# A change to a kernel

A Trainium2 kernel in raw Bass. Each change is traced through the code before it is run; then its result is given, and at the end why.

## The inputs

From the reference program:

~~~python
kernel_name = 'mk_perceiver_d2_seqx_r4_e1a62c'
~~~

The reference program's inputs, by name, type and shape:

~~~text
x: float32 [32, 32, 512]
ctx_512: float32 [32, 257, 128]
L0_xattn_Wq: float32 [2048, 512]
L0_xattn_w_kc_q: float32 [16, 128, 384]
L0_xattn_w_kc_kv: float32 [16, 128, 128]
L0_xattn_W_qr: float32 [16, 384, 64]
L0_xattn_W_kr: float32 [16, 128, 64]
L0_xattn_Wo: float32 [512, 2048]
L0_attn_Wq: float32 [512, 512]
L0_attn_bq: float32 [512]
L0_attn_Wk: float32 [512, 64]
L0_attn_bk: float32 [64]
L0_attn_Wv: float32 [512, 64]
L0_attn_bv: float32 [64]
L0_attn_Wo: float32 [512, 512]
L0_attn_bo: float32 [512]
L0_ffn_SU_ug: float32 [512]
L0_ffn_SU_dp: float32 [2048]
L0_ffn_Wscale_ug: float32 [4096]
L0_ffn_Wscale_dp: float32 [512]
L0_ffn_W_up: float32 [2048, 512]
L0_ffn_W_gate: float32 [2048, 512]
L0_ffn_W_down: float32 [512, 2048]
L1_xattn_Wq: float32 [2048, 512]
L1_xattn_w_kc_q: float32 [16, 128, 384]
L1_xattn_w_kc_kv: float32 [16, 128, 128]
L1_xattn_W_qr: float32 [16, 384, 64]
L1_xattn_W_kr: float32 [16, 128, 64]
L1_xattn_Wo: float32 [512, 2048]
L1_attn_w_qkv: float32 [512, 1536]
L1_attn_w_out: float32 [512, 512]
L1_attn_q_gamma: float32 [32]
L1_attn_k_gamma: float32 [32]
L1_ffn_gate_weight: float32 [32, 512]
L1_ffn_gate_up_proj: float32 [32, 384, 512]
L1_ffn_down_proj: float32 [32, 512, 192]
L1_ffn_layer_alpha: float32 []
~~~

## The kernel

This version passes the check below. Parts that the changes do not touch are left out, as marked.

~~~python
from contextlib import ExitStack
import numpy as np
import concourse.bass as bass
from concourse import mybir
ALU = mybir.AluOpType
ACT = mybir.ActivationFunctionType
F32 = mybir.dt.float32
F32R = mybir.dt.float32r
U32 = mybir.dt.uint32
AX_X = mybir.AxisListType.X
P = 128
BANK = 512
B, S, D = 32, 32, 512
TOK = B * S
NT = TOK // P
BPT = P // S
KD = D // P
L, DC = 257, 128
LC = (L - 1) // P
XH, XK, DCQ, RR = 16, 128, 384, 64
QC = DCQ // P
AH, DH = 16, 32
HPT = P // DH
AT = AH // HPT
KVH = 2
INTER = 2048
FC = INTER // P
NE, EI, TOPK, TAU = 32, 192, 8, 0.05
E2 = EI - P
NEG = -1e30
L0_PACK = {"wq": D, "kcq": QC * XK, "qr": QC * RR, "kr": DC}
L1_PACK = {"wq": KD * XK, "kcq": DCQ, "qr": DCQ + DCQ // 2, "kr": DC}
OUT_PACK = DC + D
OUT_HEADS = 4
SLOT = 2560
NSLOT = 3
def columns(pack):
    at, out = 0, {}
    for name, n in pack.items():
        out[name] = (at, at + n)
        at += n
    return out, at
class Engine:
    def __init__(self, sem):
        self.sem, self.count, self.steps = sem, 0, []
    def __call__(self, step, *after):
        self.count += 1
        self.steps.append((step, after, True))
        return (self.sem, self.count)
    def quiet(self, step, *after):
        self.steps.append((step, after, False))
    def now(self):
        return (self.sem, self.count)
    def emit(self, eng):
        reached = {}
        def wait(mark):
            if mark is None:
                return
            if isinstance(mark, list):
                for m in mark:
                    wait(m)
                return
            sem, value = mark
            if reached.get(id(sem), 0) < value:
                eng.wait_ge(sem, value)
                reached[id(sem)] = value
        for step, after, counted in self.steps:
# ... lines 68 to 73 left out
    def __init__(self, ap, sem=None):
        self.ap, self.sem, self.landed = ap, sem, 0
        self.marks, self.taken = [], False
    @property
    def free(self):
        return self.marks
    @free.setter
    def free(self, marks):
        self.marks, self.taken = marks, False
class Ring:
    def __init__(self, slots):
        self.slots, self.n = slots, 0
    def take(self):
        slot = self.slots[self.n % len(self.slots)]
        self.n += 1
        assert not slot.taken, "taken again before its readers are known"
        slot.taken = True
        return slot
def build_kernel(nc, d, out, last_phase=6):
    with ExitStack() as ctx:
        def sem(name):
            return ctx.enter_context(nc.semaphore(name))
        def keep(name, shape, dt=F32):
            return ctx.enter_context(nc.sbuf_tensor(name, shape, dt))
        pe, act, dve, pool, sp = (Engine(sem(f"s_{n}")) for n in ("pe", "act", "dve", "pool", "sp"))
        compute = (pe, act, dve, pool)
        def dma(slot, dst, src, *after, queue=None):
            slot.landed += 16
            (queue or sp).quiet(lambda e: e.dma_start(dst, src).then_inc(slot.sem, 16), *after)
            return (slot.sem, slot.landed)
        def barrier():
            marks = [q.now() for q in compute]
            for q in compute:
                q.quiet(None, marks)
            return marks
        def phase_start():
            marks = list(arena_left)
            ahead[:] = [normalise_tile(i) for i in range(2)]
            for q in compute:
                q.quiet(None, marks)
            return marks
        banks = ctx.enter_context(nc.psum_tensor("banks", [P, 8, BANK], F32))
        def psum(first, n=1):
            return banks[:, first:first + n, :].rearrange("p a n -> p (a n)")
# ... lines 118 to 128 left out
        combine_rows = nc.dram_tensor("combine_rows", (NE, TOK), F32, kind="Internal").ap()
        const = Slot(None, sem("s_const"))
        def load_weights(src, n):
            slot = wring.take()
            ready = dma(slot, slot.ap[:, 0:n], src[:, 0:n], list(slot.free))
            return slot, ready
# ... lines 135 to 146 left out
        def x_written(i, mark):
            x_ready[i] = mark if isinstance(mark, list) else [mark]
            if i == NT - 1:
                arena_left[:] = [q.now() for q in compute]
            m1 = dve(lambda e: e.bn_stats(stats[:, i, :], x[:, i, :]), x_ready[i])
            m2 = dve(lambda e: e.bn_aggr(moments[:, i, :], stats[:, i, :]), m1)
            m3 = dve(lambda e: e.tensor_scalar(rstd[:, i:i + 1], moments[:, i, 1:2], 1e-5, None, ALU.add), m2)
            rstd_ready[i] = pool(lambda e: e.tensor_tensor(rstd[:, i:i + 1], rstd[:, i:i + 1], power[:, 0:1], ALU.pow),
                                 m3, power_set)
        def normalise_tile(i):
            buf = xn.take()
            return buf, dve(lambda e: e.tensor_scalar(buf.ap[:], x[:, i, :], moments[:, i, 0:1], rstd[:, i:i + 1],
                                                      ALU.subtract, ALU.mult), rstd_ready[i], list(buf.free))
# ... lines 160 to 172 left out
        def layernorm(sink):
            ready = []
            for i in range(NT):
                if i + 4 < NT and rstd_ready[i + 4] is None:
                    x_written(i + 4, x_ready[i + 4])
                if i + 2 < NT:
                    ahead.append(normalise_tile(i + 2))
                ready.append(turn_tile(i, ahead[i], sink))
            return ready
        def split(dst, src, after, hi_engine=None, lo_engine=None):
            hi_engine, lo_engine = hi_engine or act, lo_engine or dve
            copy = (lambda e: e.copy(dst[0], src)) if hi_engine is act else (lambda e: e.tensor_copy(dst[0], src))
            hi = hi_engine(copy, after)
            lo = lo_engine(lambda e: e.tensor_tensor(dst[1], src, dst[0], ALU.subtract), hi, after)
            return [hi, lo]
        def split_sink(dst):
            return lambda i, src, after: split(tuple(v[:, :, i * P:(i + 1) * P] for v in dst), src, after)
        def parts(w, m):
            return [(w[0], m[0]), (w[0], m[1]), (w[1], m[0])]
        def cut(pair, *index):
            return tuple(v[index] for v in pair)
        def mm_group(out_ap, pairs, after=()):
            for n, (w, m) in enumerate(pairs):
                step = lambda e, n=n, w=w, m=m: e.matmul(out_ap, w, m, start=n == 0, stop=n == len(pairs) - 1)
                if n < len(pairs) - 1:
                    pe.quiet(step, *(after if n == 0 else ()))
                else:
                    return pe(step, *(after if n == 0 else ()))
        def cross_attention(name, rope_q):
# ... lines 202 to 204 left out
            with ExitStack() as arena:
                def sb(n, shape, dt=F32):
                    return arena.enter_context(nc.sbuf_tensor(f"{name}_{n}", shape, dt))
                qT = sb("qT", [P, NT, XH, P])
                q_done = [[None, None] for _ in range(XH)]
                with ExitStack() as part:
                    def sbp(n, shape, dt=F32):
                        return part.enter_context(nc.sbuf_tensor(f"{name}_{n}", shape, dt))
# ... lines 213 to 216 left out
                    def tokens(k, t):
                        return cut(hT, slice(None), k, slice(t * BANK, (t + 1) * BANK))
                    def q_cols(h, t):
                        return qT[:, t * (NT // 2):(t + 1) * (NT // 2), h, :]
                    def tiles(ap):
                        return ap.rearrange("p (i n) -> p i n", n=P)
                    weights = {}
                    def fetch(h):
                        weights[h] = first_heads.pop(0) if first_heads else load_weights(d[f"{name}_heads"][h], width)
                    def w(h, key, rows=P):
                        a, b = cols[key]
                        return weights[h][0].ap[0:rows, a:b]
# ... lines 229 to 233 left out
                        def fold_1(h):
                            bank, dst = small.take(), t1.take()
                            kcq = w(h, "kcq").rearrange("p (c k) -> p c k", c=QC)
                            qr = w(h, "qr").rearrange("p (c r) -> p c r", c=QC)
                            m = mm_group(bank.ap[0:RR, 0:XK], [(qr[:, c, :], kcq[:, c, :]) for c in range(QC)],
                                         (list(bank.free), weights[h][1]))
                            T1[h] = (dst, act(lambda e: e.copy(dst.ap[:], bank.ap[0:RR, 0:XK]), m, list(dst.free)))
                            bank.free = [T1[h][1]]
                        def fold_2(h):
                            bank, dst = small.take(), t2.take()
                            src, ready = T1[h]
                            m = mm_group(bank.ap[:, 0:DC], [(src.ap[:], w(h, "kr", RR))], (list(bank.free), ready))
                            src.free = [m]
                            T2[h] = (dst, dve(lambda e: e.tensor_copy(dst.ap[:], bank.ap[:, 0:DC]), m, list(dst.free)))
                            bank.free = [T2[h][1]]
                        def fold_3(h):
                            bank, dst = small.take(), mq.take()
                            src, ready = T2[h]
                            for k in range(KD):
                                m = mm_group(bank.ap[:, k * P:(k + 1) * P], [(w(h, "wq")[:, k * P:(k + 1) * P], src.ap[:])],
                                             (list(bank.free), ready))
                            src.free = [m]
                            MQ[h] = (dst, split(cut(dst.ap, slice(None)), bank.ap, [m, list(dst.free)]))
                            bank.free = MQ[h][1]
# ... lines 258 to 283 left out
                    else:
# ... lines 285 to 288 left out
                        tabs_ready = dma(tabs, sinq[:].rearrange("p a n -> p (a n)"), d["sinq"], queue=act)
                        ubuf = Ring([Slot(sbp(f"u_{i}", [P, 2, QC, DC])) for i in range(2)])
                        qh = Ring([Slot(tuple(sbp(f"qh_{v}{i}", [P, BANK], F32R) for v in ("hi", "lo"))) for i in range(2)])
                        wsplit = Ring([Slot(tuple(sbp(f"ws_{v}{i}", [P, KD * XK + DCQ], F32R) for v in ("hi", "lo")))
                                       for i in range(2)])
                        WS = {}
                        def split_weights(h):
                            dst = wsplit.take()
                            WS[h] = (dst, split(cut(dst.ap, slice(None)), weights[h][0].ap[:, 0:KD * XK + DCQ],
                                                [weights[h][1], list(dst.free)], act, pool))
                        ybuf = Ring([Slot(sbp(f"y_{i}", [P, 2, BANK])) for i in range(4)])
                        U, QH, Y = {}, {}, {}
                        def fold_u(h):
                            dst = ubuf.take()
                            marks = []
                            for v in range(2):
                                bank = small.take()
                                for c in range(QC):
                                    at = c * P + v * (DCQ // 2)
                                    m = mm_group(bank.ap[:, c * P:(c + 1) * P],
                                                 [(w(h, "qr", RR)[:, at:at + P], w(h, "kr", RR))],
                                                 (list(bank.free), weights[h][1]))
                                marks.append(act(lambda e, v=v, bank=bank: e.copy(
                                    dst.ap[:, v, :, :].rearrange("p c n -> p (c n)"), bank.ap[:, 0:QC * P]), m, list(dst.free)))
                                bank.free = [marks[-1]]
                            U[h] = (dst, marks)
                        def query(h, t):
                            bank, dst = wide.take(), qh.take()
                            src, ready = WS[h]
                            m = mm_group(bank.ap, [p for k in range(KD) for p in parts(
                                cut(src.ap, slice(None), slice(k * XK, (k + 1) * XK)), tokens(k, t))],
                                         (list(bank.free), ready, h_ready))
                            QH[h, t] = (dst, split(cut(dst.ap, slice(None)), bank.ap, [m, list(dst.free)]))
                            bank.free = QH[h, t][1]
                        def widen(h, t, c):
                            bank, dst = wide.take(), ybuf.take()
                            src, ready = QH[h, t]
                            at = KD * XK + c * P
                            m = mm_group(bank.ap, parts(cut(WS[h][0].ap, slice(None), slice(at, at + P)),
                                                        cut(src.ap, slice(None))), (list(bank.free), ready))
                            src.free = [m]
                            if t == 1 and c == QC - 1:
                                WS[h][0].free = [m]
                            marks = []
                            for v, tab in enumerate((cosq, sinq)):
                                table = tab[:, c, :].rearrange("p (i s b) -> p i s b", i=1, b=1).to_broadcast([P, BANK // P, S, BPT])
                                marks.append(dve(lambda e, v=v, table=table: e.tensor_tensor(
                                    dst.ap[:, v, :].rearrange("p (i s b) -> p i s b", s=S, b=BPT),
# ... lines 337 to 341 left out
                        def narrow(h, t, c):
# ... lines 343 to 354 left out
                            if c == QC - 1:
                                q_done[h][t] = act(lambda e: e.copy(q_cols(h, t), tiles(bank.ap)), m)
                                bank.free = [q_done[h][t]]
                                if t == 1:
# ... lines 359 to 363 left out
                        LAG = 2
                        fetch(0)
                        split_weights(0)
                        h_ready = layernorm(split_sink(hT))
                        for s_, slot in zip(wide2.slots, ln_banks.slots):
                            s_.free = list(slot.free)
                        query(0, 0)
                        for n in range(len(items) + LAG):
                            if n < len(items):
                                h, t, c = items[n]
                                if c == 0 and t == 0:
                                    fold_u(h)
                                    if h + 1 < XH:
                                        fetch(h + 1)
                                        split_weights(h + 1)
                                if c == 1:
                                    nxt = (h, 1) if t == 0 else (h + 1, 0)
                                    if nxt[0] < XH:
                                        query(*nxt)
                                widen(h, t, c)
                            if n >= LAG:
                                narrow(*items[n - LAG])
                out_weights = [load_weights(d[f"{name}_out"][n], OUT_HEADS * OUT_PACK) for n in range(NSLOT)]
                last = barrier()
                wn = sb("wn", [P, XH, D])
                wn_done = []
                def fold_out(h, bank):
                    n = h // OUT_HEADS
                    if n == len(out_weights):
                        out_weights.append(load_weights(d[f"{name}_out"][n], OUT_HEADS * OUT_PACK))
                    slot, ready = out_weights[n]
                    at = (h % OUT_HEADS) * OUT_PACK
                    m = mm_group(bank.ap, [(slot.ap[:, at:at + DC], slot.ap[:, at + DC:at + OUT_PACK])],
                                 (list(bank.free), ready))
                    wn_done.append(act(lambda e: e.copy(wn[:, h, :], bank.ap), m))
                    bank.free = [wn_done[-1]]
                    slot.free = [m]
                craw = Ring([Slot(sb(f"craw{i}", [P, 3, DC]), sem(f"s_{name}_c{i}")) for i in range(2)])
                rot = sb("rot", [P, 3, DC])
                kv = Ring([Slot(sb(f"kv{i}", [P, 3, DC])) for i in range(5)])
                kvT = Ring([Slot(sb(f"kvT{i}", [P, LC * P + S])) for i in range(4)])
                prob = Ring([Slot(sb(f"prob{i}", [P, 4, LC * P])) for i in range(3)])
                pT = Ring([Slot(sb(f"pT{i}", [P, LC, BANK])) for i in range(2)])
                small4 = Ring([Slot(sb(f"small4_{i}", [P, 5, 4])) for i in range(4)])
                s_banks = Ring([Slot(psum(i)) for i in range(3)])
                t_banks = Ring([Slot(psum(4, 2))])
                c_bank = Slot(psum(6))
                k_bank = Slot(psum(7))
                o_bank = Slot(psum(3))
                KV, KT, PR, PT = {}, {}, {}, {}
                def of_batch(b, head=0, n=XH):
                    cols = qT[:, b // BPT, :, :].rearrange("p h n -> p (h n)")
                    return cols[:, head * P + b % BPT:(head + n) * P:BPT]
                rot_free = [None]
                def keys(b):
                    raw, dst = craw.take(), kv.take()
                    for c in range(LC):
                        dma(raw, raw.ap[:, c, :], d["ctx"][b, c * P:(c + 1) * P, :], list(raw.free), last)
                    ready = dma(raw, raw.ap[:, LC, :], d["ctx"][b, L - 1:L, :].to_broadcast([P, DC]))
                    hw = DC // 2
                    m1 = pool(lambda e: e.tensor_tensor(dst.ap[:], raw.ap[:], kcos[:], ALU.mult), ready, list(dst.free), const_ready)
                    m2 = pool(lambda e: e.tensor_tensor(rot[:, :, 0:hw], raw.ap[:, :, hw:DC], ksin[:, :, 0:hw], ALU.mult), rot_free[0])
                    m3 = pool(lambda e: e.tensor_tensor(rot[:, :, hw:DC], raw.ap[:, :, 0:hw], ksin[:, :, hw:DC], ALU.mult))
                    m4 = pool(lambda e: e.tensor_tensor(dst.ap[:], dst.ap[:], rot[:], ALU.add), m1, m2, m3)
                    raw.free = [m3]
                    rot_free[0] = m4
                    m5 = pool(lambda e: e.tensor_tensor(dst.ap[:, 0:LC, :], dst.ap[:, 0:LC, :],
                                                        dst.ap[:, LC:LC + 1, :].to_broadcast([P, LC, DC]), ALU.subtract), m4)
                    KV[b] = (dst, m5)
                def keys_T(b):
                    src, ready = KV[b]
                    dst = kvT.take()
                    for c in range(LC):
                        pe.quiet(lambda e, c=c: e.transpose(k_bank.ap[:, c * P:(c + 1) * P], src.ap[:, c, :], ident[:]),
                                 ready, list(k_bank.free))
                    m = pe(lambda e: e.transpose(k_bank.ap[:, LC * P:LC * P + S], src.ap[0:S, LC, :], ident[0:S, 0:S]))
                    done = act(lambda e: e.copy(dst.ap[:], k_bank.ap[:, 0:LC * P + S]), m, list(dst.free))
                    k_bank.free = [done]
                    KT[b] = (dst, done)
                def scores(b):
                    kt, ready = KT[b]
                    dst, small = prob.take(), small4.take()
                    mx, neg, sums, tail, rec = (small.ap[:, n, :] for n in range(5))
                    got = []
                    for g in range(2):
                        bank = s_banks.take()
                        for r in range(2):
                            m = mm_group(bank.ap[:, r * 256:(r + 1) * 256],
                                         [(of_batch(b, 8 * g + 4 * r, 4), kt.ap[:, 0:LC * P])], (list(bank.free), ready))
                        got.append((bank, dve(lambda e, g=g, bank=bank: e.tensor_reduce(
                            mx[:, 2 * g:2 * g + 2], bank.ap.rearrange("p (r n) -> p r n", r=2), AX_X, ALU.max),
                            m, list(small.free))))
                    m2 = dve(lambda e: e.tensor_scalar(neg, mx, -1.0, 0.0, ALU.mult, ALU.min), [m for _, m in got])
                    for r in range(4):
                        bank = got[r // 2][0]
                        m3 = act(lambda e, r=r, bank=bank: e.activation(
                            dst.ap[:, r, :], bank.ap[:, (r % 2) * 256:(r % 2 + 1) * 256], ACT.Exp, bias=neg[:, r:r + 1],
                            accum_out=sums[:, r:r + 1]), m2, list(dst.free))
                        if r % 2:
                            bank.free = [m3]
                    m4 = act(lambda e: e.activation(tail, neg, ACT.Exp))
                    m5 = dve(lambda e: e.tensor_tensor(sums, sums, tail, ALU.add), m4)
                    m6 = dve(lambda e: e.reciprocal(rec, sums), m5)
                    for r in range(4):
                        m7 = dve(lambda e, r=r: e.tensor_scalar(dst.ap[:, r, :], dst.ap[:, r, :], rec[:, r:r + 1], None, ALU.mult), m6)
                    small.free = [m7]
                    PR[b] = (dst, m7)
                def turn(b):
                    src, ready = PR[b]
                    bank, dst = t_banks.take(), pT.take()
                    for c in range(LC):
                        for r in range(4):
                            step = lambda e, c=c, r=r: e.transpose(bank.ap[:, c * BANK + r * P:c * BANK + (r + 1) * P],
                                                                   src.ap[:, r, c * P:(c + 1) * P], ident[:])
                            if r < 3:
                                pe.quiet(step, ready, list(bank.free))
                            else:
                                m = pe(step)
                        if c == 0:
                            d0 = act(lambda e: e.copy(dst.ap[:, 0, :], bank.ap[:, 0:BANK]), m, list(dst.free))
                        else:
                            d1 = dve(lambda e: e.tensor_copy(dst.ap[:, 1, :], bank.ap[:, BANK:2 * BANK]), m, list(dst.free))
                    src.free = [m]
                    bank.free = [d0, d1]
                    PT[b] = (dst, [d0, d1])
                ctx_done = {}
                def values(b):
                    src, ready = PT[b]
                    v, _ = KV[b]
                    kt, _ = KT[b]
                    m = mm_group(c_bank.ap, [(v.ap[:, c, :], src.ap[:, c, :]) for c in range(LC)], (list(c_bank.free), ready))
                    src.free = [m]
                    v.free = [m]
                    ctx_done[b] = dve(lambda e: e.tensor_scalar(
                        of_batch(b), c_bank.ap,
                        kt.ap[:, LC * P:LC * P + 1], None, ALU.add), m)
                    c_bank.free = [ctx_done[b]]
                    kt.free = [ctx_done[b]]
                def output(i, part):
                    for h in range(4 * part, 4 * part + 4):
                        step = lambda e, h=h: e.matmul(o_bank.ap, qT[:, i, h, :], wn[:, h, :], start=h == 0, stop=h == XH - 1)
                        waits = (list(o_bank.free) if h == 0 else None, ctx_done[i * BPT + BPT - 1], wn_done)
                        if h < XH - 1:
                            pe.quiet(step, *waits)
                        else:
                            m = pe(step, *waits)
                            done = dve(lambda e: e.tensor_tensor(x[:, i, :], x[:, i, :], o_bank.ap, ALU.add), m)
                            o_bank.free = [done]
                            x_written(i, done)
                LAG_TURN, LAG_VALUES = 2, 3
                FIRST = XH - (LAG_VALUES + BPT)
                keys(0)
                keys(1)
                for h in range(FIRST):
                    fold_out(h, (o_bank, c_bank)[h % 2])
                keys_T(0)
                for b in range(B + LAG_VALUES + BPT):
                    if b < B:
# ... lines 522 to 534 left out
        def self_attention(name, groups, normed):
# ... lines 536 to 540 left out
            with ExitStack() as arena:
                def sb(n, shape, dt=F32):
                    return arena.enter_context(nc.sbuf_tensor(f"{name}_{n}", shape, dt))
# ... lines 544 to 546 left out
                banks_o = ln_banks = Ring([Slot(psum(7))])
                hT = Ring([Slot(tuple(sb(f"hT_{v}{i}", [P, KD, P], F32R) for v in ("hi", "lo"))) for i in range(3)])
                H = {}
                NORM = dict(enumerate(ahead))
                def turn_input(i):
                    dst = hT.take()
                    def sink(i, src, after):
                        b_major = tuple(v[:, :, :].rearrange("p k (b s) -> p k b s", s=S) for v in dst.ap)
                        return split(b_major, src.rearrange("p k (s b) -> p k b s", s=S), [after, list(dst.free)])
                    H[i] = (dst, turn_tile(i, NORM[i], sink))
                turn_input(0)
# ... lines 558 to 568 left out
                else:
                    bias = {}
                    for key, n in (("bq", D), ("bk", kw), ("bv", vw), ("bo", D)):
                        bias[key] = sb(key, [P, n])
                        tabs_ready = dma(tabs, bias[key][:], d[f"{name}_{key}"].to_broadcast([P, n]))
                w_q, w_k, w_v = (tuple(sb(f"{key}_{v}", [P, KD, n], F32R) for v in ("hi", "lo"))
                                 for key, n in (("wq", D), ("wk", kw), ("wv", vw)))
                w_ready = []
                for dst, slot, ready, n in ((w_q, wq, wq_ready, D), (w_k, wk, wk_ready, kw), (w_v, wv, wv_ready, vw)):
                    w_ready.append(split(cut(dst, slice(None)), slot.ap[:, 0:KD * n].rearrange("p (k n) -> p k n", k=KD),
                                         [ready], act, pool if slot is wk else dve))
                    slot.free = w_ready[-1]
                if normed:
# ... lines 582 to 590 left out
                for r in (kbd, vbd):
                    for s_ in r.slots:
                        s_.free = [pool(lambda e, s_=s_: e.memset(s_.ap[:], 0.0))]
                qn = Ring([Slot(sb(f"qn{i}", [P, D])) for i in range(3)])
                kn = Ring([Slot(sb(f"kn{i}", [P, kw])) for i in range(3)])
# ... lines 596 to 607 left out
                Q, K, V, QT, KB, VB, PB, OB, EX, PTB, PJ = ({} for _ in range(11))
                heads = lambda ap: ap.rearrange("p (h d) -> p h d", d=DH)
                def head_norms(i, todo):
                    ss, rs = ([tiny[:, i, 2 * w + n, :] for w in range(2)] for n in range(2))
                    m, copied = {}, {}
                    for w, (src, dst, ready) in enumerate(todo):
                        m[w] = act(lambda e, w=w, src=src: e.activation(sq[w][:], src, ACT.Square), ready, sq_free[w])
                        copied[w] = act(lambda e, src=src, dst=dst: e.copy(dst.ap[:], src), ready, list(dst.free))
                    for w in range(2):
                        m[w] = dve(lambda e, w=w: e.tensor_reduce(ss[w], heads(sq[w][:]), AX_X, ALU.add), m[w])
# ... lines 618 to 672 left out
                def finish_projection(i):
                    if normed:
                        todo, norms, copied = PJ[i]
                        done = normalise(i, todo, norms, copied)
                        for w in range(2):
                            (Q, K)[w][i] = (todo[w][1], done[w])
# ... lines 679 to 740 left out
                def weigh(i):
                    dst, c4 = EX[i]
                    sm, rc = tiny[:, i, 5, :], tiny[:, i, 6, :]
                    bc = lambda ap: ap.rearrange("p (h o) -> p h o", o=1).to_broadcast([P, AH, S])
                    c5 = dve(lambda e: e.tensor_reduce(sm, dst.ap[:], AX_X, ALU.add), c4)
                    c6 = dve(lambda e: e.reciprocal(rc, sm), c5)
                    c7 = pool(lambda e: e.tensor_tensor(dst.ap[:], dst.ap[:], bc(rc), ALU.mult), c6)
                    PB[i] = (dst, c7)
                def turn_weights(i):
                    src, ready = PB[i]
                    bank, dst = banks_t.take(), pTb.take()
                    for t in range(AT):
                        m = pe(lambda e, t=t: e.transpose(bank.ap[:, t * P:(t + 1) * P],
                                                          src.ap[:, t * HPT:(t + 1) * HPT, :], ident[:]),
                               ready, list(bank.free))
                    src.free = [m]
                    done = act(lambda e: e.copy(dst.ap[:].rearrange("p t n -> p (t n)"), bank.ap), m, list(dst.free))
                    bank.free = [done]
                    PTB[i] = (dst, done)
# ... lines 760 to 775 left out
                def output(i):
                    src, ready = OB[i]
                    bank = banks_o.take()
                    m = mm_group(bank.ap, [(src.ap[:, t, :], w_o[:, t, :]) for t in range(AT)],
                                 (list(bank.free), ready, wo_ready))
                    src.free = [m]
                    done = dve(lambda e: e.tensor_tensor(x[:, i, :], x[:, i, :], bank.ap, ALU.add), m)
                    bank.free = [done]
                    if not normed:
                        done = pool(lambda e: e.tensor_tensor(x[:, i, :], x[:, i, :], bias["bo"][:], ALU.add), done)
                    x_written(i, done)
                def run(stage, i):
                    if 0 <= i < NT:
                        stage(i)
                def normalise_input(i):
                    NORM[i] = normalise_tile(i)
# ... lines 792 to 803 left out
        def hadamard_ffn(name):
            nonlocal ln_banks
            start = phase_start()
            with ExitStack() as arena:
                def sb(n, shape, dt=F32):
                    return arena.enter_context(nc.sbuf_tensor(f"{name}_{n}", shape, dt))
                WDT = [load_weights(d["wdT"][q], 4 * D) for q in range(2)]
# ... lines 811 to 820 left out
                ugs = Ring([Slot(tuple(sb(f"ug_{v}{i}", [P, KD * P], F32R) for v in ("hi", "lo"))) for i in range(3)])
# ... lines 822 to 828 left out
                hT = tuple(sb(f"hT_{v}", [P, KD, TOK], F32R) for v in ("hi", "lo"))
                hs = z[:, 4:8, :]
                def scale_sink(i, src, after):
                    scale = su_ug[:].rearrange("p (k o) -> p k o", o=1).to_broadcast([P, KD, P])
                    return [dve(lambda e: e.tensor_tensor(hs[:, :, i * P:(i + 1) * P], src, scale, ALU.mult), after, tabs_ready)]
                ln_banks = Ring([Slot(psum(6)), Slot(psum(7))])
                h_ready = layernorm(scale_sink)
                def butterfly_ops(src, dst, stride):
                    n = src.shape[1]
                    return [(dst[:, at + (stride if op == ALU.subtract else 0), :], src[:, at, :], src[:, at + stride, :], op)
                            for at in range(n) if not at & stride for op in (ALU.add, ALU.subtract)]
                def butterfly(eng, src, dst, stride, after):
                    return [eng(lambda e, o=o: e.tensor_tensor(*o), after) for o in butterfly_ops(src, dst, stride)]
# ... lines 842 to 876 left out
                def butterfly_steps():
                    for src, dst, stride in stages:
                        marks = []
                        before = stage_marks[-1]
                        for n, o in enumerate(butterfly_ops(src, dst, stride)):
                            marks.append((dve if n % 2 else pool)(lambda e, o=o: e.tensor_tensor(*o), before))
                            yield
                        stage_marks.append(marks)
                steps = butterfly_steps()
                uw = {}
                def split_up(n):
                    a, u = n // 2, 1 - n % 2
                    if n % 4 == 0:
                        uw["slot"] = load_weights(d["wug"][a // 2], 2 * 2 * KD * P)
                    slot, landed = uw["slot"]
                    at = ((a % 2) * 2 + u) * KD * P
                    w_ = ugs.take()
                    uw[n] = (w_, split(cut(w_.ap, slice(None)), slot.ap[:, at:at + KD * P], [landed, list(w_.free)], act, pool))
                    if n % 4 == 3:
                        slot.free = uw[n][1]
                split_up(0)
                z_ready = []
                for a in range(FC):
                    gate, up = pairs.take(), pairs.take()
                    for u, unit in ((1, gate), (0, up)):
# ... lines 902 to 905 left out
                        for t in range(2):
                            m = mm_group(unit.ap[:, t * BANK:(t + 1) * BANK],
                                         [p for k in range(KD) for p in parts(
                                             cut(w_.ap, slice(None), slice(k * P, (k + 1) * P)),
                                             cut(hT, slice(None), k, slice(t * BANK, (t + 1) * BANK)))],
                                         (list(unit.free), ready, hx_ready[t]))
                        w_.free = [m]
# ... lines 913 to 929 left out
                for i in range(NT):
                    bank = tail_banks.take()
                    m = mm_group(bank.ap, [(z[:, a, i * P:(i + 1) * P], down[:, a, :]) for a in range(FC)],
                                 (list(bank.free), z_ready, stage_marks[4]))
                    buf = xn.take()
# ... lines 935 to 939 left out
        def experts(name):
            nonlocal ln_banks
            start = phase_start()
            with ExitStack() as arena:
                def sb(n, shape, dt=F32):
                    return arena.enter_context(nc.sbuf_tensor(f"{name}_{n}", shape, dt))
# ... lines 946 to 953 left out
                tabs_ready = dma(tabs, alpha[:], d["alpha"].to_broadcast([P, 1]), queue=act)
                hT = tuple(sb(f"hT_{v}", [P, KD, TOK], F32R) for v in ("hi", "lo"))
                cT = sb("cT", [NE, TOK])
                combine = sb("combine", [P, NT, NE])
# ... lines 958 to 965 left out
                def chain(step, *after):
                    return dve(step, dve.now(), *after)
                def lone(step, *after):
                    return pool(step, pool.now(), *after)
                def per_tile(ap, n):
                    return ap.rearrange("p (i o) -> p i o", o=1).to_broadcast([P, NT, n])
                gates = tuple(sb(f"gate_{v}", [P, KD, NE], F32R) for v in ("hi", "lo"))
                gate_ready = split(cut(gates, slice(None)), gate[:], [tabs_ready])
                ln_banks = Ring([Slot(psum(0)), Slot(psum(1))])
                wgu = Ring([Slot(tuple(sb(f"wgu_{v}{i}", [P, KD * 2 * EI], F32R) for v in ("hi", "lo"))) for i in range(2)])
                wdn = Ring([Slot(tuple(sb(f"wdn_{v}{i}", [P, 3 * D], F32R) for v in ("hi", "lo"))) for i in range(2)])
                z1b = Ring([Slot(tuple(sb(f"z1_{v}{i}", [P, TOK], F32R) for v in ("hi", "lo"))) for i in range(3)])
                z2b = Ring([Slot(tuple(sb(f"z2_{v}{i}", [P, TOK], F32R) for v in ("hi", "lo"))) for i in range(2)])
                work = Ring([Slot(sb(f"work{i}", [P, TOK])) for i in range(3)])
                crow = Ring([Slot(sb(f"crow{i}", [P, TOK]), sem(f"s_{name}_c{i}")) for i in range(2)])
                W, WD, WG, C, Z1, Z2 = ({} for _ in range(6))
                rows_stored = [None]
                GU = KD * 2 * EI
                def fetch(e_):
                    W[e_] = load_weights(d["experts"][e_], SLOT if e_ % 2 == 0 else SLOT - D)
                def fetch_row(e_):
                    row = crow.take()
                    C[e_] = (row, dma(row, row.ap[:], combine_rows[e_:e_ + 1, :].to_broadcast([P, TOK]),
                                      list(row.free), rows_stored[0]))
                def split_weights(e_):
                    slot, ready = W[e_]
                    dst = wgu.take()
                    WG[e_] = (dst, split(cut(dst.ap, slice(None)), slot.ap[:, 0:GU], [ready, list(dst.free)], act, lone))
                    if e_ % 2 == 0:
                        WD[e_ // 2] = (wdn.take(), [])
                    down, marks = WD[e_ // 2]
                    at, n = (0, 2 * D) if e_ % 2 == 0 else (2 * D, D)
                    marks += split(cut(down.ap, slice(None), slice(at, at + n)), slot.ap[:, GU:GU + n],
                                   [ready, list(down.free)], act, lone)
                    slot.free = WG[e_][1] + marks[-2:]
                fetch(0)
                fetch(1)
                h_ready = layernorm(split_sink(hT))
                split_weights(0)
                wide_rows, tall_rows = psum(6, 2), psum(4)
                for t in range(TOK // BANK):
                    m = mm_group(wide_rows[0:NE, t * BANK:(t + 1) * BANK],
                                 [p for k in range(KD) for p in parts(tuple(v[:, k, :] for v in gates),
                                                                      cut(hT, slice(None), k, slice(t * BANK, (t + 1) * BANK)))],
                                 (h_ready[4 * t:4 * t + 4], gate_ready))
                copied = act(lambda e: e.copy(cT[:], wide_rows[0:NE, :]), m)
                for i in range(NT):
                    m = pe(lambda e, i=i: e.transpose(tall_rows[:, i * NE:(i + 1) * NE], cT[:, i * P:(i + 1) * P],
                                                      ident[0:NE, 0:NE]), copied)
                lg = tall_rows[:, 0:NT * NE].rearrange("p (i n) -> p i n", i=NT)
                chain(lambda e: e.tensor_reduce(one[:, 0, :], lg, AX_X, ALU.max), m)
                c1 = chain(lambda e: e.tensor_tensor(pb[:], lg, per_tile(one[:, 0, :], NE), ALU.subtract))
                c2 = act(lambda e: e.activation(pb[:], pb[:], ACT.Exp), c1)
                chain(lambda e: e.tensor_reduce(one[:, 1, :], pb[:], AX_X, ALU.add), c2)
                chain(lambda e: e.reciprocal(one[:, 2, :], one[:, 1, :]))
                chain(lambda e: e.tensor_tensor(pb[:], pb[:], per_tile(one[:, 2, :], NE), ALU.mult))
                for i in range(NT):
                    chain(lambda e, i=i: e.max(top[:, i, :], pb[:, i, :]))
                    chain(lambda e, i=i: e.max_index(at[:, i, :], top[:, i, :], pb[:, i, :]))
                chain(lambda e: e.tensor_copy(atf[:], at[:]))
                chain(lambda e: e.tensor_reduce(one[:, 3, :], top[:], AX_X, ALU.add))
                chain(lambda e: e.tensor_scalar(one[:, 3, :], one[:, 3, :], 1e-12, None, ALU.max))
                chain(lambda e: e.reciprocal(one[:, 3, :], one[:, 3, :]))
                chain(lambda e: e.tensor_tensor(rw[:], top[:], per_tile(one[:, 3, :], TOPK), ALU.mult))
                chain(lambda e: e.tensor_scalar(top[:], rw[:], alpha[:, 0:1], None, ALU.mult))
                chain(lambda e: e.tensor_scalar(act_[:], top[:], TAU, None, ALU.is_ge))
# ... lines 1032 to 1059 left out
                def hidden(e_):
                    w_, ready = WG[e_]
                    def product(col):
                        unit = units.take()
                        for t in range(2):
                            m = mm_group(unit.ap[:, t * BANK:(t + 1) * BANK],
                                         [p for k in range(KD) for p in parts(
                                             cut(w_.ap, slice(None), slice(k * 2 * EI + col, k * 2 * EI + col + P)),
                                             cut(hT, slice(None), k, slice(t * BANK, (t + 1) * BANK)))],
                                         (list(unit.free), ready, h_ready))
                        return unit, m
                    def begin(gate_ap, g_done, rows):
                        buf = work.take()
                        return buf, act(lambda e: e.activation(buf.ap[rows, :], gate_ap, ACT.Silu), g_done, list(buf.free))
                    def weigh(buf, a1, rows):
                        row, row_ready = C[e_]
                        return lone(lambda e: e.tensor_tensor(buf.ap[rows, :], buf.ap[rows, :], row.ap[rows, :], ALU.mult),
                                    a1, row_ready)
                    def finish(buf, a2, up_ap, u_done, rows, dst, dst_free, lo_engine):
                        b_ = buf.ap[rows, :]
                        a3 = dve(lambda e: e.tensor_tensor(b_, up_ap, b_, ALU.mult), a2, u_done)
                        buf.free = split(tuple(v[rows, :] for v in dst.ap), b_, [a3, dst_free], lo_engine=lo_engine)
                        return a3
                    everything = slice(0, P)
                    mine, other = (slice(0, E2), slice(E2, P)) if e_ % 2 == 0 else (slice(E2, P), slice(0, E2))
                    if e_ == NE - 1:
                        gu, gu_done = product(P)
# ... lines 1087 to 1095 left out
                    def finish_first():
                        a2 = weigh(buf1, a1, everything)
                        z1 = z1b.take()
                        u.free = [finish(buf1, a2, u.ap, u_done, everything, z1, list(z1.free), dve)]
                        Z1[e_] = (z1, buf1.free)
                    def finish_rest():
                        if e_ % 2 == 0:
                            Z2[e_ // 2] = (z2b.take(), [])
                        z2, marks = Z2[e_ // 2]
                        a2 = weigh(buf2, b1, mine)
                        b3 = finish(buf2, a2, gu.ap[mine, :], gu_done, mine, z2, list(z2.free), lone)
                        gu.free = [b1, b3]
                        marks += buf2.free
                        C[e_][0].free = [b3]
                    return finish_first, finish_rest
                first = hidden(0)
                split_weights(1)
                unit = Slot(psum(6, 2))
                for i in range(NT):
                    m = pe(lambda e, i=i: e.transpose(unit.ap[0:NE, i * P:(i + 1) * P], combine[:, i, :], ident[:]), routed)
                c3 = act(lambda e: e.copy(cT[:], unit.ap[0:NE, :]), m)
                rows = Slot(None, sem(f"s_{name}_rows"))
                rows_stored[0] = dma(rows, combine_rows, cT[:], c3)
# ... lines 1119 to 1139 left out
                AHEAD = 3
# ... lines 1141 to 1172 left out
            def _(eng):
                sp.emit(eng)
            @block.tensor
            def _(eng):
                pe.emit(eng)
            @block.scalar
            def _(eng):
                act.emit(eng)
            @block.vector
            def _(eng):
                dve.emit(eng)
            @block.gpsimd
            def _(eng):
                pool.emit(eng)
def constants():
    f = np.float32
    def rope(n, dim):
        inv = (f(1.0) / f(10000.0) ** (np.arange(0, dim, 2, dtype=f) / f(dim))).astype(f)
        return (np.arange(n, dtype=f)[:, None] * inv[None, :]).astype(f)
# ... lines 1192 to 1194 left out
    def by_key(t):
        return np.ascontiguousarray(np.stack([t[0:P], t[P:2 * P], np.broadcast_to(t[L - 1:L], (P, DC))], 1)).reshape(P, -1)
# ... lines 1197 to 1207 left out
    c["acos"] = np.tile(np.cos(fa).astype(f), (BPT, 1))
    c["asin"] = np.tile((np.sin(fa) * sa).astype(f), (BPT, 1))
    c["mask"] = np.tile(np.where(np.arange(S)[:, None] >= np.arange(S)[None, :], f(0), f(NEG)), (BPT, 1)).astype(f)
# ... lines 1211 to 1221 left out
    def padded(a, rows=P):
        out = np.zeros((*a.shape[:-2], rows, a.shape[-1]), f)
        out[..., :a.shape[-2], :] = a
        return out
    def by_partition(a):
        n = a.shape[-1]
        return c(a.reshape(-1, P, n).transpose(1, 0, 2)).reshape(P, -1)
# ... lines 1229 to 1292 left out
def unlayout(out):
    return np.asarray(out).reshape(NT, S, BPT, D).transpose(0, 2, 1, 3).reshape(B, S, D)
def kernel(**inputs):
    import concourse.bacc as bacc
    from concourse.bass_utils import run_bass_kernel_spmd
    arrays = layout({k: np.asarray(v) for k, v in inputs.items()})
    nc = bacc.Bacc("TRN2", target_bir_lowering=False, num_devices=1)
    d = {k: nc.dram_tensor(f"in_{k}", a.shape, mybir.dt.from_np(a.dtype), kind="ExternalInput").ap()
         for k, a in arrays.items()}
    out = nc.dram_tensor("out", (TOK, D), F32, kind="ExternalOutput").ap()
    build_kernel(nc, d, out)
    result = run_bass_kernel_spmd(nc, [{f"in_{k}": a for k, a in arrays.items()}], core_ids=[0])
    return unlayout(result.results[0]["out"])
~~~

## The check

Each version is built for the chip and then run in the instruction-level simulator with its race detector on. The run must end, and the outputs must be finite and agree with the reference within bounds. A version can fail by a data race, a semaphore race, a deadlock, NaN or inf, wrong values, a read of memory that it has not written, or a refusal by the build. The simulator fills memory that was never written with NaN and refuses most reads of bytes that still belong to an earlier tile. The race detector takes semaphore waits and drains, with what follows from them, as order. Queue order serves between TensorE's matmuls and transposes, except in the row-tile case below; on another engine it does not order a compute instruction's write after an earlier compute instruction's read, whatever the distance. It also counts as data races, when nothing orders them, two engines on one PSUM bank and 32-partition quadrant, reads included; two matmuls from different row tiles of one tiling mode into one bank and quadrant; and two Pool instructions in which different Q7 cores both read or both write the same 16 partitions, the cores being counted from each operand's start partition. A wait on an engine's compute instruction covers its earlier compute instructions. Most reads of SBUF or PSUM bytes last written under another tensor's name are refused, padding included.

## Change 1, to the kernel above

~~~diff
--- before.py
+++ after.py
@@ -403,14 +403,15 @@
                 kv = Ring([Slot(sb(f"kv{i}", [P, 3, DC])) for i in range(5)])
                 kvT = Ring([Slot(sb(f"kvT{i}", [P, LC * P + S])) for i in range(4)])
                 prob = Ring([Slot(sb(f"prob{i}", [P, 4, LC * P])) for i in range(3)])
-                pT = Ring([Slot(sb(f"pT{i}", [P, LC, BANK])) for i in range(2)])
+                pT = Ring([Slot(tuple(sb(f"pT_{v}{i}", [P, LC, BANK], F32R) for v in ("hi", "lo"))) for i in range(2)])
+                kvs = Ring([Slot(tuple(sb(f"kvs_{v}{i}", [P, LC, DC], F32R) for v in ("hi", "lo"))) for i in range(2)])
                 small4 = Ring([Slot(sb(f"small4_{i}", [P, 5, 4])) for i in range(4)])
                 s_banks = Ring([Slot(psum(i)) for i in range(3)])
                 t_banks = Ring([Slot(psum(4, 2))])
                 c_bank = Slot(psum(6))
                 k_bank = Slot(psum(7))
                 o_bank = Slot(psum(3))
-                KV, KT, PR, PT = {}, {}, {}, {}
+                KV, KT, PR, PT, VS, VS_ready = {}, {}, {}, {}, {}, {}
                 def of_batch(b, head=0, n=XH):
                     cols = qT[:, b // BPT, :, :].rearrange("p h n -> p (h n)")
                     return cols[:, head * P + b % BPT:(head + n) * P:BPT]
@@ -471,6 +472,7 @@
                 def turn(b):
                     src, ready = PR[b]
                     bank, dst = t_banks.take(), pT.take()
+                    done = []
                     for c in range(LC):
                         for r in range(4):
                             step = lambda e, c=c, r=r: e.transpose(bank.ap[:, c * BANK + r * P:c * BANK + (r + 1) * P],
@@ -479,19 +481,21 @@
                                 pe.quiet(step, ready, list(bank.free))
                             else:
                                 m = pe(step)
-                        if c == 0:
-                            d0 = act(lambda e: e.copy(dst.ap[:, 0, :], bank.ap[:, 0:BANK]), m, list(dst.free))
-                        else:
-                            d1 = dve(lambda e: e.tensor_copy(dst.ap[:, 1, :], bank.ap[:, BANK:2 * BANK]), m, list(dst.free))
+                        done += split(cut(dst.ap, slice(None), c), bank.ap[:, c * BANK:(c + 1) * BANK], [m, list(dst.free)])
                     src.free = [m]
-                    bank.free = [d0, d1]
-                    PT[b] = (dst, [d0, d1])
+                    bank.free = done
+                    PT[b] = (dst, done)
+                    kv_, _ = KV[b]
+                    VS[b] = kvs.take()
+                    kv_.free = split(cut(VS[b].ap, slice(None)), kv_.ap[:, 0:LC, :], [list(VS[b].free)], pool, pool)
+                    VS_ready[b] = list(kv_.free)
                 ctx_done = {}
                 def values(b):
                     src, ready = PT[b]
-                    v, _ = KV[b]
+                    v = VS[b]
                     kt, _ = KT[b]
-                    m = mm_group(c_bank.ap, [(v.ap[:, c, :], src.ap[:, c, :]) for c in range(LC)], (list(c_bank.free), ready))
+                    m = mm_group(c_bank.ap, [p for c in range(LC) for p in parts(
+                        cut(v.ap, slice(None), c), cut(src.ap, slice(None), c))], (list(c_bank.free), ready, VS_ready[b]))
                     src.free = [m]
                     v.free = [m]
                     ctx_done[b] = dve(lambda e: e.tensor_scalar(
@@ -1000,8 +1004,8 @@
                     slot.free = WG[e_][1] + marks[-2:]
                 fetch(0)
                 fetch(1)
+                split_weights(0)
                 h_ready = layernorm(split_sink(hT))
-                split_weights(0)
                 wide_rows, tall_rows = psum(6, 2), psum(4)
                 for t in range(TOK // BANK):
                     m = mm_group(wide_rows[0:NE, t * BANK:(t + 1) * BANK],
~~~

### Trace

1. The diff in order.
   - Hunk 1: `pT` becomes two slots of hi/lo F32R pairs of [P, 2, 512]. A new ring `kvs` has two slots of hi/lo pairs of [P, 2, 128]. Dictionaries `VS` and `VS_ready` are added.
   - Hunk 2: `turn` evacuates banks 4 and 5 through `split` (act high, dve low). It then splits `kv_.ap[:, 0:LC, :]` on pool into `kvs` and sets `kv_.free` to the two pool marks.
   - Hunk 3: `values` runs six F32R products into bank 6 and frees the `kvs` slot. It no longer touches `kv`.
   - Hunk 4: in `experts`, `split_weights(0)` moves ahead of `layernorm`.

2. Space: old `pT` is 2·2·512·4 = 8192 bytes per partition and new `pT` is 16384. `kvs` adds 2·2·2·128·4 = 4096, so growth is 12288 bytes. The visible arena is qT 65536, wn 32768, craw 3072, rot 1536, kv 7680, kvT 4608, prob 12288, pT 16384, kvs 4096 and small4 320, about 145 KiB. The weight ring, of NSLOT = 3 slots of 2560 fp32, is 30 KiB if sized so, and x is 16 KiB. The remaining constants are left out, so no exact total can be formed. What is visible does not exceed the roughly 208 KiB the Trainium skill's SBUF page gives as usable.

3. `turn`'s PSUM side. For c = 0 the four transposes end in a counted `m`. Act copies bank 4 after `m`, and dve subtracts after `hi, after`, so the two engines do not meet in bank 4. While they read bank 4, PE writes bank 5, a different bank. `bank.free = done` holds four marks, and the next `turn` waits for all of them. `pT` reuse waits on `src.free = [m]` from `values(b-2)` through `list(dst.free)`. These accesses are ordered.

4. Operand legality. `cut(dst.ap, slice(None), c)` is [P, 512], matching the bank slice. `cut(VS[b].ap, slice(None))` is [P, 2, 128], matching `kv_.ap[:, 0:LC, :]`. With `hi_engine` equal to pool, `split` uses `tensor_copy`. Both pool operands are in SBUF, so pool's ban from PSUM is respected. Both matmul operands are F32R with K = 128, M = 128, N = 512. Six terms from `parts` drop only low×low, so precision is not a concern.

5. Does the pool split read `kv` after its writer? `KV[b]`'s mark m5 is discarded by `kv_, _ = KV[b]`, and the split waits only on `list(VS[b].free)`, which is empty for the first two batches. For b = 0, `keys(1)` is queued on pool before the loop. Its m4 waits on its own m1, m2, m3, which come after m5 of `keys(0)`; a wait covers the engine's earlier instructions. For a middle batch, later `keys` calls do the same. For b = 31, the low half of `turn(30)` waits on its high half, queued after m5 of `keys(31)`. The read is covered. PE's wait on `VS_ready[b]` covers both halves before `values(b)`, and `v.free = [m]` protects `kvs` reuse.

6. Who else reads the `kv` slot? `keys_T(b)` transposes `src.ap[:, c, :]` and `src.ap[0:S, LC, :]` on PE. The only guard for the next writer is `list(dst.free)` on m1 of `keys(b+5)`. Before the change that list held `values(b)`'s PE mark, which covered `keys_T(b)`, earlier in PE's queue. Now it holds two pool marks. Does waiting on pool still imply that the transposes are done?

7. Middle trip, b = 10. The high copy waits on `VS[10].free`, which is the PE mark of `values(8)`. By `LAG_VALUES = 3` that is issued around trip 11. `keys_T(10)` must precede `scores(10)`, around trip 10, so it is earlier in PE's queue. Pool thereby learns that `keys_T(10)` finished, and `keys(15)` is ordered.

8. First trips. `kvs` slots 0 and 1 start with `marks = []`, so the splits in `turn(0)` and `turn(1)` wait on no PE mark. The first pool split with a PE wait is in `turn(2)`, on `values(0)`. With `LAG_TURN = 2`, that falls at trip 4.
   `keys(5)` is the sixth taker of a five-slot ring, so it reuses slot 0, which `keys_T(0)` reads. The lines that issue `keys` in the loop are left out (522 to 534). `keys(0)` and `keys(1)` are issued before the loop and `keys_T(0)` once, which fits a lead of two for `keys` and one for `keys_T`. That puts `keys(5)` at trip 3, ahead of `turn(2)`.

9. Does any other edge close this? Before `keys(5)`, pool's visible waits in this section are context DMA marks, `dst.free`, `rot_free`, `const_ready` and its own marks. The context DMAs wait on `raw.free = [m3]`, a pool mark, and on `last`, taken before any `keys_T`. The pool work in `x_written` follows `output`, which needs `ctx_done` of batch 3, later still. `fold_out` uses only PE and act. No PE completion after the barrier reaches pool. Thus m1 of `keys(5)`, writing `dst.ap[:]` in slot 0, has no order against the `keys_T(0)` transposes reading that slot. The Trainium skill's overview states that engines run in parallel and synchronise only through semaphores, so program distance does not help. This is a read on PE and a write on pool with nothing between.

10. `keys(6)` on slot 1 is exposed too if it is queued before `turn(2)`. If it comes after, the wait on `values(0)` covers `keys_T(1)`. That order is unseen.

11. Hunk 4: act and pool have already waited on `start`'s marks through `phase_start`, so the old arena's bytes are free. `split_weights(0)` waits for `fetch(0)`, issued just above and not dependent on `layernorm`. `lone` waits on earlier pool work only. The moved call therefore makes no cycle, and `wgu` is written before `hidden(0)` waits for it.

12. Weighing. PSUM, operand types, `kvs` handoff and the moved expert split close. The fault is the reassigned `kv_.free`, which drops the PE reader `keys_T` from the guard. Steady state is saved by the `kvs` wait, but the first reuse of slot 0 is not, given the lead implied by the printed prologue. The forecast is a data race on `kv0` between `keys_T(0)` and m1 of `keys(5)`. The remaining doubt is the hidden loop order.

Verdict before the run: it fails with a data race (chance of passing: 14 in 100).

### Result

The version failed with a data race.

~~~text
RaceCondition: Single-core race (core 0)
WRITE(L0x_kv0) without proper synchronization with prior op READ(L0x_kv0) which is PE instruction #554, but this WRITE is only synchronized with PE instructions through #548.
Prior Instruction I-1413 :  PE Matmult wait:S[s_pool]>=14 out=[dt.float32@banks_set+3584:[[4096, 128], [1, 128]]] in=[dt.float32@ident_set:[[128, 128], [1, 128]], dt.float32@L0x_kv0_set:[[384, 128], [1, 128]]] start_tensor_calc=True stop_tensor_calc=True is_transpose=True tile_size=(128, 128) tile_position=(0, 0) 
Current Instruction I-18017 :  PL TensorTensor wait:S[s_pool]>=36 out=[dt.float32@L0x_kv0_set:[[384, 128], [1, 384]]] in=[dt.float32@L0x_craw1_set:[[384, 128], [1, 384]], dt.float32@kcos_set:[[384, 128], [1, 384]]] op=AluOpType.mult  update:S[s_pool]++1
Prior Instruction Traceback:
  File 
~~~

## Trying a fix

Steps 8 and 9 found it: I-1413 (PE #554, output at bank 7's offset 3584) is `keys_T(0)` reading `kv0`; I-18017, reading `craw1`, is m1 of `keys(5)`, ordered only through #548. The split must wait for `KT[b][1]`, so that its marks imply the transposes.

~~~diff
--- before.py
+++ after.py
@@ -488,5 +488,5 @@
                     kv_, _ = KV[b]
                     VS[b] = kvs.take()
-                    kv_.free = split(cut(VS[b].ap, slice(None)), kv_.ap[:, 0:LC, :], [list(VS[b].free)], pool, pool)
+                    kv_.free = split(cut(VS[b].ap, slice(None)), kv_.ap[:, 0:LC, :], [list(VS[b].free), KT[b][1]], pool, pool)
                     VS_ready[b] = list(kv_.free)
                 ctx_done = {}
~~~

`KT[b][1]` is act's copy, which waits for the last transpose of `keys_T(b)`; PE's earlier transposes are covered with it. Both pool marks then follow those reads, and m5 too, so m1 of `keys(b+5)` is ordered from the first reuse on. The copy depends on no later pool step, so no cycle appears, and no space is added. What remains is a fault the first one hid, in the F32R products or the moved expert split; neither shows one. Chance of passing: 88 in 100.

The patched version passed the check.

The pass confirms the cure. The added wait gives up one overlap: in the first two batches the Pool split can no longer run beside those transposes, which only read the same slot. From batch 2 on, by the order that step 7 takes from lines left out, the wait for `values(b-2)` had already put the split after them. Only the next write needs the order, so "must" in the try was too strong: `KT[b][1]` added to the marks in `kv_.free` would order that write as well. The moved `split_weights(0)` passes with the rest but was not tested alone, and the patched version was not run on a chip.

## Why change 1 failed

Before the change, `v.free = [m]` in `values` left a PE mark that comes after `keys_T(b)` in PE's queue, so it covered those reads too. The change put Pool marks in its place, and in the first two batches nothing made those follow the transposes. By the check's rule, a write must be ordered after another engine's read. The Trainium skill's overview says engines synchronise only through semaphores and calls unsynchronised access a real hazard. A chip could therefore transpose overwritten keys (not run).

The trace in hindsight. The forecast was right. Step 9 was false in two sentences: `fold_out` does not use only PE and act, and a PE completion after the barrier does reach Pool. The nine `fold_out` matmuls (`FIRST` is 9) stand between the barrier and transpose #554, so #548 is one of them, `fold_out(3)` if each is one instruction. Its mark likely travels through the `load_weights` call of `fold_out(12)`, which waits for `slot.free` on the sp queue ahead of the context DMAs of `keys(5)`. That matmul still precedes `keys_T(0)`, so the conclusion stands. Step 1 puts the new body of `turn` in hunk 2, but in the diff it stands in hunk 3 with `values`; hunk 2 adds only `done = []`. Step 11 leaves out that `lone`, called through `split`, also waits for act's high half and for the load; neither depends on later Pool work, so no cycle follows.

Steps 6, 8 and 9 decided it. Step 8 rested on the unprinted loop order, and the message confirms it: 14 up to the end of `keys(0)`, 20 for four more `keys` calls and 2 for the split make the 36 that m1 of `keys(5)` waits for. So `turn(0)`'s split is queued after `keys(4)` and before `keys(5)`.

Steps 7 and 10 also leaned on those unprinted lines. If `keys(4)` and `turn(0)` share a trip, `keys(6)` likewise precedes `turn(2)`, so step 10's exposure of slot 1 is likely too (not run). The patched version's wait covers that slot as well.

To carry over. When a change replaces the mark in a buffer's free list, above all with one of another engine, check that the new mark still follows every earlier reader that the old mark covered through its queue. Run the first reuse by hand, where helper rings still have empty free lists.
